# A change to a kernel

A Trainium2 kernel in raw Bass. Each change is traced through the code before it is run; then its result is given, and at the end why.

## The kernel

This version passes the check below. Parts that the changes do not touch are left out, as marked.

~~~python
import math
from contextlib import ExitStack
import concourse.bass as bass
from concourse import mybir
F32 = mybir.dt.float32
F32R = mybir.dt.float32r
BF16 = mybir.dt.bfloat16
F16 = mybir.dt.float16
I32 = mybir.dt.int32
ALU = mybir.AluOpType
ACT = mybir.ActivationFunctionType
AX = mybir.AxisListType.X
N = 1250
R = 125
T = N // R
D = 512
K = D // 128
# ... lines 18 to 21 left out
NP = 16 * WINDOW
CH = [(0, 418), (418, 416), (834, 416)]
class Stage:
# ... lines 25 to 32 left out
    def sb(self, name, shape, dt=F32):
        return self.ctx.enter_context(self.nc.sbuf_tensor(f"{self.name}_{name}", shape, dt))
    def ps(self, name, shape, dt=F32):
        return self.ctx.enter_context(self.nc.psum_tensor(f"{self.name}_{name}", shape, dt))
    def sem(self, name):
        sem = self.ctx.enter_context(self.nc.semaphore(f"{self.name}_{name}"))
        self.sems.append(sem)
        return sem
    def kept_sem(self, name):
        return self.nc.alloc_semaphore(f"{self.name}_{name}")
    def clear(self):
        for sem in self.sems:
            self.nc.sync.sem_clear(sem)
# ... lines 46 to 49 left out
    def __init__(self, eng, sem, base=0):
        self.eng, self.sem, self.base, self.n = eng, sem, base, 0
# ... lines 52 to 61 left out
    c["ident"] = ctx.enter_context(nc.sbuf_tensor("ident", [128, 128], F32))
# ... lines 63 to 65 left out
        filled, made = s.sem("filled"), s.sem("made")
# ... lines 67 to 78 left out
def stage_adjacency(nc, c, src_t, dst_t, dst_rows, A, AT):
    W = WINDOW
# ... lines 81 to 83 left out
    OB, AB = 3, 3
# ... lines 85 to 113 left out
        zeroed = s.sem("zeroed")
# ... lines 115 to 121 left out
        unit_done = s.sem("unit_done")
# ... lines 123 to 147 left out
            dve.tensor_scalar(diag[:], c["ident"][0:G, 0:G], gmin[:, 0:1], float(NP - W), ALU.mult, ALU.min)\
# ... lines 149 to 274 left out
def products3(pe, out, w, x, first, last):
    (wh, wl), (xh, xl) = w, x
    pe.matmul(out, wh, xh, start=first, stop=False)
    pe.matmul(out, wh, xl, start=False, stop=False)
    return pe.matmul(out, wl, xh, start=False, stop=last)
def rows(t, n=R):
    return slice(t * n, (t + 1) * n)
def row_moments(dve, link, x, stats, mv, arrival=lambda t: None):
# ... lines 283 to 289 left out
def inverse_root(dve, link, y, v, r, factor=1.0):
# ... lines 291 to 310 left out
        tp = s.ps("tp", [128, 2, K, 128])
        hp = s.ps("hp", [128, 4, 512])
# ... lines 313 to 319 left out
        turned = s.sem("turned")
        fm_hi = s.sem("fm_hi")
        fm_ready = s.sem("fm_ready")
        wi_hi = s.sem("wi_hi")
        wi_ready = s.sem("wi_ready")
        h_done = s.sem("h_done")
        h_hi = s.sem("h_hi")
# ... lines 327 to 331 left out
        units = [(ch, m) for ch in range(len(CH)) for m in range(K)]
# ... lines 333 to 404 left out
            def turn(t):
                pe.wait_ge(xn_ready, t + 1)
                if t >= 2:
                    pe.wait_ge(fm_ready, t - 1)
                for k in range(K):
                    p = pe.transpose(tp[:, t % 2, k, 0:R], xs[:, t, k * 128:(k + 1) * 128], c["ident"][0:R, 0:R])
                p.then_inc(turned, 1)
# ... lines 412 to 508 left out
        wo = s.sb("wo", [128, 2, K, D], F32R)
# ... lines 510 to 559 left out
        o_done = s.sem("o_done")
# ... lines 561 to 603 left out
                d = dve.tensor_scalar(diag[:, j, :], c["ident"][:], kmx[:, j:j + 1], None, ALU.mult)
# ... lines 605 to 778 left out
            def turn(t):
                pe.wait_ge(q_ready, t + 1)
                if t >= 2:
                    pe.wait_ge(q_lo, t - 1)
                for j in range(K):
                    p = pe.transpose(qt[:, t % 2, j, 0:R], q[:, t, rows(j, 128)], c["ident"][0:R, 0:R])
                p.then_inc(q_turned, 1)
# ... lines 786 to 798 left out
LAYERS = 3
KC = 3 * K
def stage_fuse(nc, c, w_fwd, w_bwd, w_self_t, wc_dram):
    with Stage(nc, "fuse") as s:
# ... lines 803 to 806 left out
        wo = s.sb("wo", [128, 2, 2, D], F32R)
        acc = s.ps("acc", [128, 4, D])
        raw_in = [[s.sem(f"raw_in{b}{i}") for i in range(3)] for b in range(2)]
# ... lines 810 to 819 left out
        U = 2 * K
# ... lines 821 to 825 left out
            def load(l):
                b = l % 2
                w_self = view(w_self_t[l])
                for i, w in enumerate((w_fwd, w_bwd)):
                    sp.dma_start(wx_raw[:, b, i], view(w[l])).then_inc(raw_in[b][i], 16)
                    sp.dma_start(ws_raw[:, b, part_of(i)], w_self[:, part_of(i)]).then_inc(raw_in[b][i], 16)
                sp.dma_start(ws_raw[:, b, own], w_self[:, own]).then_inc(raw_in[b][2], 16)
# ... lines 833 to 888 left out
        def _(dve):
            for what, l, i in all_steps():
# ... lines 891 to 901 left out
                else:
                    for u in range(i * K, (i + 1) * K):
                        dve.wait_ge(hi_o, l * U + u + 1)
# ... lines 905 to 907 left out
        def _(pe):
            for l in range(LAYERS):
                for u in range(U):
# ... lines 911 to 916 left out
                    for k in range(K):
                        p = products3(pe, acc[:, u % 4, :],
                                      (wx[:, 0, i, k, rows(m, 128)], wx[:, 1, i, k, rows(m, 128)]),
                                      (ws[:, 0, K * (1 + i) + k, :], ws[:, 1, K * (1 + i) + k, :]),
                                      k == 0, k == K - 1)
                    p.then_inc(done, 1)
def stage_gnn(nc, c, A, AT, at_dram, wc_dram, ht_dram, h_dram):
    FWD, OWN, BWD = 0, 1, 2
    WB, GB, AB = 3, 3, 3
    with Stage(nc, "gnn") as s:
        hT = s.sb("hT", [128, 2, K, N], F32R)
        z = s.sb("z", [R, 2, T, D], F32R)
        u = s.sb("u", [R, T, D])
        wc = s.sb("wc", [128, 2, 2, K, D], F32R)
        ab = s.sb("ab", [R, AB, T, R], F32R)
        rdeg = s.sb("rdeg", [R, 2, T])
        wp = s.ps("wp", [R, WB, D])
        gp = s.ps("gp", [R, GB, D])
        tp = s.ps("tp", [128, 2, K, 128])
        h_in = [s.sem(f"h_in{j}") for j in range(T // 2)]
        wc_in = [s.sem(f"wc_in{b}") for b in range(2)]
# ... lines 938 to 946 left out
        turned = s.sem("turned")
        h_hi = s.sem("h_hi")
# ... lines 949 to 976 left out
        def _(sp):
# ... lines 978 to 984 left out
            def inputs(j):
                for part in range(2):
                    sp.dma_start(hT[:, part, :, rows(j, 2 * R)].bitcast(F32),
                                 ht_dram[part, :, rows(j, 2 * R)].rearrange("(k p) n -> p k n", p=128))\
                      .then_inc(h_in[j], 16)
            inputs(0)
            weights(0)
            for j in range(1, T // 2):
                inputs(j)
            weights(1)
            sp.dma_start(at_dram, AT[:]).then_inc(at_out, 16)
            for n in range(2, 3 * LAYERS):
                sp.wait_ge(w_done, (n - 1) * T)
                weights(n)
            for t in range(T):
                sp.wait_ge(h_up, t + 1)
                sp.dma_start(h_dram[rows(t), :], u[:, t, :]).then_inc(stored, 16)
            sp.wait_ge(stored, 16 * T)
            sp.wait_ge(at_out, 16)
        @block.tensor
        def _(pe):
            def weigh(l, i, t):
# ... lines 1007 to 1032 left out
            def turn(l, t):
                n = turn_no(l, t)
                pe.wait_ge(summed, sum_no(l, 1, t) + 1)
                if n >= 2:
                    pe.wait_ge(h_lo, n - 1)
                for k in range(K):
                    p = pe.transpose(tp[:, n % 2, k, 0:R], u[:, t, rows(k, 128)], c["ident"][0:R, 0:R])
                p.then_inc(turned, 1)
# ... lines 1041 to 1048 left out
        def _(act):
            def lift(g):
# ... lines 1051 to 1053 left out
                act.activation(ab[:, g % AB], (AT, A)[d][:, :, rows(t)], ACT.Copy).then_inc(a_up, 1)
            def weighed(l, i, t):
                w = weigh_no(l, i, t)
                act.wait_ge(w_done, w + 1)
                if i == OWN:
                    if l:
                        act.wait_ge(turned, turn_no(l - 1, t) + 1)
                    act.activation(u[:, t, :], wp[:, w % WB, :], ACT.Copy).then_inc(own_out, 1)
                else:
                    act.activation(z[:, 0, t, :], wp[:, w % WB, :], ACT.Copy).then_inc(z_hi, 1)
            def high(l, t):
                n = turn_no(l, t)
                act.wait_ge(turned, n + 1)
                act.activation(hT[:, 0, :, rows(t)], tp[:, n % 2, :, 0:R], ACT.Relu).then_inc(h_hi, 1)
# ... lines 1068 to 1076 left out
            for t in range(T):
                act.wait_ge(summed, sum_no(LAYERS - 1, 1, t) + 1)
                act.activation(u[:, t, :], u[:, t, :], ACT.Relu).then_inc(h_up, 1)
        @block.vector
        def _(dve):
            for d, m in enumerate((A, AT)):
                dve.tensor_reduce(rdeg[:, d], m[:, :, 0:N], AX, ALU.add).then_inc(deg, 1)
            dve.wait_ge(deg, 2)
            dve.tensor_scalar(rdeg[:], rdeg[:], 1.0, None, ALU.max).then_inc(deg, 1)
            dve.wait_ge(deg, 3)
            dve.reciprocal(rdeg[:], rdeg[:]).then_inc(deg, 1)
            dve.wait_ge(deg, 4)
            for what, l, i, t in steps():
# ... lines 1090 to 1103 left out
                elif what == "turn":
                    n = turn_no(l, t)
                    dve.wait_ge(h_hi, n + 1)
                    dve.scalar_tensor_tensor(out=hT[:, 1, :, rows(t)], in0=tp[:, n % 2, :, 0:R], scalar=0.0,
# ... lines 1108 to 1119 stand in the diff
    NT = len(terms)
    DEEP = 5
    with Stage(nc, name) as s:
# ... lines 1123 to 1130 left out
        rstd, var, root = (s.sb(n, [R, T]) for n in ("rstd", "var", "root"))
        iota_i = s.sb("iota_i", [R, T, E], I32)
# ... lines 1133 to 1139 stand in the diff
        lgs = s.sb("lgs", [R, T, E])
        lmx = s.sb("lmx", [R, T])
        t1 = s.sb("t1", [R, T, E])
        oh = s.sb("oh", [R, top, T, E])
        sel = s.sb("sel", [R, T, E])
        slots = s.sb("slots", [R, T, E])
        carry = s.sb("carry", [R, T + 1, E])
        mx, sm, id1 = (s.sb(n, [R, T]) for n in ("mx", "sm", "id1"))
        slot_f = s.sb("slot_f", [R, top, T])
# ... lines 1149 to 1154 stand in the diff
        row_e, row_b, left = (s.sb(n, [1, NP]) for n in ("row_e", "row_b", "left"))
        tp = s.ps("tp", [128, 2, K, 128])
        lg = s.ps("lg", [R, T, E])
# ... lines 1158 to 1165 left out
        turned = s.sem("turned")
        fm_hi = s.sem("fm_hi")
        fm_ready = s.sem("fm_ready")
# ... lines 1169 to 1176 left out
        zeroed = s.kept_sem("zeroed")
# ... lines 1178 to 1246 left out
        def _(dve):
# ... lines 1248 to 1321 left out
            dve.sem_inc(sel_ready, 1)
# ... lines 1323 to 1343 left out
            dve.sem_inc(slots_ready, 1)
            link(dve.tensor_tensor(cmp_[:], ends[0:1, :].unsqueeze(1).to_broadcast([1, NP, E]),
# ... lines 1346 to 1351 stand in the diff
            link(dve.tensor_tensor(cmp_[:], cmp_[:], ends[0:1, :].unsqueeze(1).to_broadcast([1, NP, E]), ALU.mult))
            link(dve.tensor_reduce(left[:], cmp_[:], AX, ALU.add))
            link(dve.scalar_tensor_tensor(out=left[:], in0=num[:], scalar=-float(CHUNK), in1=left[:],
                                          op0=ALU.mult, op1=ALU.add))
            link(dve.tensor_scalar(left[:], left[:], CHUNK / 2, 1.0, ALU.is_gt, ALU.add))
            link(dve.tensor_tensor(row_b[:], row_b[:], left[:], ALU.mult))
# ... lines 1358 to 1405 stand in the diff
            with eng.Fori(0, NP // UNROLL) as j:
                for o in range(UNROLL):
                    i = j * UNROLL + o
                    used = eng.value_load(table[0:1, 1, bass.ds(i, 1)], min_val=0, max_val=2)
                    with eng.If(used > 1):
# ... lines 1411 to 1592 stand in the diff
        yt = s.sb("yt", [R, top, T, D])
        xs = s.sb("xs", [R, T, D])
        ex = s.sb("ex", [R, T, D]) if extra is not None else None
        x_in = s.sem("x_in")
        y_in = [s.kept_sem(f"y_in{t}") for t in range(T)]
# ... lines 1598 to 1603 left out
        def _(pool):
            for t in range(T):
                for i in range(top):
                    pool.indirect_dma_start(out=yt[:, i, t, :], out_offset=None, in_=y_dram,
                                            in_offset=bass.IndirectOffsetOnAxis(ap=slot_i[:, i, t:t + 1], axis=0))\
                        .then_inc(y_in[t], 16)
            for t in range(T):
                pool.wait_ge(y_in[t], 16 * top)
# ... lines 1612 to 1645 left out
        tp = s.ps("tp", [128, 2, K, 128])
# ... lines 1647 to 1653 left out
        turned = s.sem("turned")
        scaled = s.sem("scaled")
        fm_hi = s.sem("fm_hi")
        fm_ready = s.sem("fm_ready")
        block = s.block()
        affine = gain is not None
        last = xs if norms % 2 == 0 else xn
# ... lines 1661 to 1737 left out
        tp = s.ps("tp", [128, 4, K, 128])
# ... lines 1739 to 1745 left out
        turned = s.sem("turned")
# ... lines 1747 to 1749 left out
        last = xs if norms % 2 == 0 else xn
# ... lines 1751 to 1810 left out
def stage_heads(nc, c, fm, wq, wk, wv, bq, bk, bv, q_, k_, v_, at_dram, AT):
    with Stage(nc, "heads") as s:
# ... lines 1813 to 1821 left out
        NCH = len(CH)
        per = K * NCH
        units = [(i, m, ch) for m in range(K) for ch in range(NCH) for i in range(2)] + [(2, t, 0) for t in range(T)]
        U = len(units)
# ... lines 1826 to 1891 left out
def stage_attend(nc, c, q_, k_, v_, AT, att):
    PAIRS = 4
# ... lines 1894 to 1911 left out
        units = [(hp, ch, st) for hp in range(PAIRS) for ch in range(len(CH)) for st in range(T)]
        NU = len(units)
# ... lines 1914 to 1987 left out
def stage_att_out(nc, c, att, xn_dram, wo, bo, g1, b1, w1, bf1, w2, bf2, gn, bn, out):
    F = 2
    NCH = len(CH)
# ... lines 1991 to 2012 left out
        tp = s.ps("tp", [128, 2, K, 128])
        x_in = s.sem("x_in")
        v_in = s.sem("v_in")
        raw_in = s.sem("raw_in")
        raw2_in = s.sem("raw2_in")
        w_hi = s.sem("w_hi")
# ... lines 2019 to 2022 left out
        o_done = s.sem("o_done")
# ... lines 2024 to 2027 left out
        turned = s.sem("turned")
# ... lines 2029 to 2196 left out
        raw_in = [s.sem(f"raw_in{i}") for i in range(3)]
        b_in = s.sem("b_in")
        w_hi = s.sem("w_hi")
        w_lo = s.sem("w_lo")
        done = s.sem("done")
        used = s.sem("used")
# ... lines 2203 to 2281 left out
        tp = s.ps("tp", [128, 2, 4, 128])
# ... lines 2283 to 2303 left out
        turned = s.sem("turned")
        t_hi = s.sem("t_hi")
        t_lo = s.sem("t_lo")
        o_done = s.sem("o_done")
# ... lines 2308 to 2363 left out
            def high(n):
                act.wait_ge(f_ready, 2 * n + 2)
                if n >= 2:
                    act.wait_ge(kv_used, n - 1)
                act.activation(f2[:, n % 2, 0], f[:, n % 2].rearrange("p h i c -> p h (i c)"), ACT.Copy).then_inc(f_hi, 1)
# ... lines 2369 to 2432 left out
            def low(t):
                for g in range(2):
                    dve.wait_ge(t_hi, 2 * t + g + 1)
                    dve.tensor_tensor(qT[:, t % 2, 1, 4 * g:4 * g + 4, :], tp[:, g, :, 0:R],
                                      qT[:, t % 2, 0, 4 * g:4 * g + 4, :].bitcast(F32), ALU.subtract).then_inc(t_lo, 1)
# ... lines 2438 to 2465 left out
            def turn(t):
                n = T + t
                for g in range(2):
                    pe.wait_ge(f_ready, 2 * n + 2)
                    if t:
                        pe.wait_ge(t_lo, 2 * (t - 1) + g + 1)
                    for j in range(4):
                        p = pe.transpose(tp[:, g, j, 0:R], f[:, n % 2, 4 * g + j].rearrange("p i c -> p (i c)"),
                                         c["ident"][0:R, 0:R])
                    p.then_inc(turned, 1)
# ... lines 2476 to 2496 left out
        w_hi = s.sem("w_hi")
# ... lines 2498 to 2502 left out
        loads = 1 + (bias is not None)
# ... lines 2504 to 2540 left out
def stage_gelu_hidden(nc, c, fm, w_dram, g2):
    F = 2
    NCH = len(CH)
    U = F * NCH
    with Stage(nc, "shid") as s:
# ... lines 2546 to 2550 left out
        w_hi = s.sem("w_hi")
# ... lines 2552 to 2561 left out
        def _(pe):
            pe.wait_ge(w_lo, 1)
            for u in range(U):
# ... lines 2565 to 2567 left out
                for k in range(K):
                    cols = rows(m, 128)
# ... lines 2570 to 2573 left out
        def _(act):
            act.wait_ge(w_in, 16)
            act.activation(w[:, 0], raw[:], ACT.Copy).then_inc(w_hi, 1)
            for u in range(U):
# ... lines 2578 to 2583 left out
                act.activation(g2[:, 0, m, c0:c0 + cn], val[:, u % 2, 0:cn], ACT.Copy).then_inc(g_hi, 1)
        @block.vector
        def _(dve):
            dve.wait_ge(w_hi, 1)
# ... lines 2588 to 2593 left out
            dve.wait_ge(g_lo, U)
def build(nc, a, out):
    def dram(name, shape, dt=F32):
        return nc.dram_tensor(name, shape, dt).ap()
    x_mixed = dram("x_mixed", [N, D])
    h_dram = dram("h_dram", [N, D])
    ht_dram = dram("ht_dram", [2, D, N])
    wc_dram = dram("wc_dram", [LAYERS, 2, KC * 128, D])
    at_dram = dram("at_dram", [R, T, NP], F16)
    x1, xn1, x2, xn2 = (dram(n, [N, D]) for n in ("x1", "xn1", "x2", "xn2"))
    gnn1, lin1, mix1 = (dram(n, [N, D]) for n in ("gnn1", "lin1", "mix1"))
    x3, xn3, shared = (dram(n, [N, D]) for n in ("x3", "xn3", "shared"))
    with ExitStack() as ctx:
        c = constants(nc, ctx)
        def sb(stack, name, shape, dt=F32, side=None):
            return stack.enter_context(nc.sbuf_tensor(name, shape, dt, side=side))
# ... lines 2610 to 2622 left out
        stage_fuse(nc, c, a["L0_gnn_W_fwd"], a["L0_gnn_W_bwd"], a["L0_gnn_W_self"], wc_dram)
        with ExitStack() as left:
            A = sb(left, "A", [R, T, N], F16)
            AT = sb(left, "AT", [R, T, NP], F16)
            stage_adjacency(nc, c, a["src"], a["dst"], a["dst_rows"], A, AT)
# ... lines 2628 to 2639 stand in the diff
                                slot_i, weight, table, token_dram)
                    if extra is not None:
# ... lines 2642 to 2649 left out
        right, left = ExitStack(), ExitStack()
        fm = sb(right, "fm1", [128, K, N], side="right")
# ... lines 2652 to 2655 left out
        AT = sb(left, "AT1", [R, T, NP], F16)
# ... lines 2657 to 2666 left out
        right, left = ExitStack(), ExitStack()
        fm = sb(right, "fm2", [128, 2, K, N], F32R, side="right")
# ... lines 2669 to 2708 left out
~~~

## The check

Each version is built for the chip and then run in the instruction-level simulator with its race detector on. The run must end, and the outputs must be finite and agree with the reference within bounds. A version can fail by a data race, a semaphore race, a deadlock, NaN or inf, wrong values, a read of memory that it has not written, or a refusal by the build. The simulator fills memory that was never written with NaN and refuses most reads of bytes that still belong to an earlier tile.

## Change 1, to the kernel above

~~~diff
--- before.py
+++ after.py
@@ -1108,12 +1108,12 @@
                                              in1=hT[:, 0, :, rows(t)].bitcast(F32), op0=ALU.max, op1=ALU.subtract)\
                        .then_inc(h_lo, 1)
 E = 8
-SLOT_ROWS = 105
-SLOT_TILES = 4
+SLOT_ROWS = 128
+SLOT_TILES = 2
 CHUNK = SLOT_ROWS * SLOT_TILES
 CHUNKS = -(-N // CHUNK)
 def max_passes(top):
-    return E + top * N // CHUNK
+    return -(-(E + top * N // CHUNK) // 4) * 4
 NEAR = math.log1p(-0.02)
 def stage_route(nc, c, name, terms, gate_t, gate_b, top, x_out, xn_out, fm, slot_i, weight, table, token_dram):
     NP = max_passes(top)
@@ -1133,7 +1133,7 @@
         iota = s.sb("iota", [R, T, E])
         tok = s.sb("tok", [R, T], I32)
         tri = s.sb("tri", [R, R])
-        zero = s.sb("zero", [SLOT_ROWS, (NP + 1) * SLOT_TILES], I32)
+        zero = s.sb("zero", [SLOT_ROWS, (NP + 2) * SLOT_TILES], I32)
         sc = s.sb("sc", [R, T, E])
         ex = s.sb("ex", [R, T, E])
         masked = s.sb("masked", [R, T, E])
@@ -1149,6 +1149,7 @@
         npass = s.sb("npass", [R, E])
         ends = s.sb("ends", [R, E])
         start = s.sb("start", [R, E])
+        passes = s.sb("passes", [1, 1])
         cmp_ = s.sb("cmp", [1, NP, E])
         num_i = s.sb("num_i", [1, NP], I32)
         num = s.sb("num", [1, NP])
@@ -1346,6 +1347,7 @@
                                    num[:].unsqueeze(2).to_broadcast([1, NP, E]), ALU.is_le))
             link(dve.tensor_reduce(row_e[:], cmp_[:], AX, ALU.add))
             link(dve.tensor_scalar(row_b[:], row_e[:], float(E), None, ALU.is_lt))
+            link(dve.tensor_copy(passes[:], ends[0:1, E - 1:E]))
             link(dve.tensor_tensor(ends[:], count, start[:], ALU.add))
             link(dve.tensor_tensor(cmp_[:], iota[0:1, 0:1, :].to_broadcast([1, NP, E]),
                                    row_e[:].unsqueeze(2).to_broadcast([1, NP, E]), ALU.is_equal))
@@ -1358,48 +1360,61 @@
             link(dve.tensor_scalar(row_e[:], row_e[:], float(E - 1), None, ALU.min))
             link(dve.memset(table[:], 0))
             link(dve.tensor_copy(table[0:1, 0, 0:NP], row_e[:]))
+            link(dve.tensor_copy(table[0:1, 1, NP:NP + 1], passes[:]))
             link(dve.tensor_copy(table[0:1, 1, 0:NP], row_b[:]))
 def stage_experts(nc, c, name, top, F, func, w1, w3, w2, xn_dram, token_dram, table, y_dram):
     NP = max_passes(top)
-    FQ = 2
-    NQ = F // (128 * FQ)
-    UNROLL = 1 if NQ % 2 == 0 else 2
-    NF = FQ * NQ
-    U = SLOT_TILES + 2 * NF
-    RING = 4
-    assert U % RING == 0 and NP % UNROLL == 0
+    FQ = 256
+    KF = FQ // 128
+    NQ = F // FQ
+    RAW, SPLIT = 2, 4
+    UNROLL = max(2, SPLIT // NQ)
+    P = SLOT_TILES * NQ
+    TT = (NP + 2) * SLOT_TILES
+    BIAS = 4
+    assert NP % UNROLL == 0 and (UNROLL * NQ) % SPLIT == 0
     with Stage(nc, name) as s:
-        tok = s.sb("tok", [SLOT_ROWS, SLOT_TILES], I32)
-        xg = s.sb("xg", [SLOT_ROWS, SLOT_TILES, D])
-        fm = s.sb("fm", [128, 2, K, CHUNK], F32R)
-        wa_raw = s.sb("wa_raw", [128, 2, 2, K, FQ * 128])
-        wa = s.sb("wa", [128, 2, 2, 2, K, FQ * 128], F32R)
-        wb_raw = s.sb("wb_raw", [128, 2, FQ, D])
-        wb = s.sb("wb", [128, 2, 2, FQ, D], F32R)
-        g = s.sb("g", [128, 2, CHUNK])
-        hv = s.sb("hv", [128, 2, CHUNK])
-        hT = s.sb("hT", [128, 2, 2, CHUNK], F32R)
-        y = s.sb("y", [SLOT_ROWS, SLOT_TILES, D])
-        zero = s.sb("zero", [SLOT_ROWS, SLOT_TILES, D])
+        tok_rows = s.sb("tok_rows", [TT, 128], I32)
+        tok_f = s.sb("tok_f", [TT, 128])
+        tok = s.sb("tok", [128, TT], I32)
+        now = s.sb("now", [128, 2, SLOT_TILES], I32)
+        xg = s.sb("xg", [128, 2, SLOT_TILES, D])
+        fm = s.sb("fm", [128, 2, 2, K, CHUNK], F32R)
+        raw13 = s.sb("raw13", [128, RAW, K, 2 * FQ])
+        raw2 = s.sb("raw2", [128, RAW, KF, D])
+        w13 = s.sb("w13", [128, SPLIT, 2, K, 2 * FQ], F32R)
+        wo = s.sb("wo", [128, SPLIT, 2, KF, D], F32R)
+        g = s.sb("g", [128, 2, FQ])
+        hv = s.sb("hv", [128, 2, FQ])
+        hT = s.sb("hT", [128, 2, 2, KF, 128], F32R)
+        y = s.sb("y", [128, SLOT_TILES, D])
+        hp = s.ps("hp", [128, 2, 2 * FQ])
+        tp = s.ps("tp", [128, 2, 4, 128])
+        xp = s.ps("xp", [128, 2, K, 128])
+        yp = s.ps("yp", [128, SLOT_TILES, D])
+        tok_in = s.sem("tok_in")
+        tok_f_made = s.sem("tok_f_made")
+        tok_turned = s.sem("tok_turned")
+        tok_made = s.sem("tok_made")
+        gathered = [s.kept_sem(f"gathered{b}") for b in range(2)]
+        picked = s.sem("picked")
+        carried = s.sem("carried")
         zeroed = s.sem("zeroed")
-        ring = s.ps("ring", [128, RING, 512])
-        yp = s.ps("yp", [SLOT_ROWS, SLOT_TILES, D])
-        tok_in = s.kept_sem("tok_in")
-        gathered = s.kept_sem("gathered")
-        carried = s.sem("carried")
-        turned = s.sem("turned")
-        fm_hi = s.sem("fm_hi")
-        fm_ready = s.sem("fm_ready")
-        raw_in = [s.sem(f"raw_in{b}") for b in range(2)]
+        x_turned = s.sem("x_turned")
+        x_hi = s.sem("x_hi")
+        x_ready = s.sem("x_ready")
+        raw_in = [s.sem(f"raw_in{b}") for b in range(RAW)]
         w_hi = s.sem("w_hi")
         w_ready = s.sem("w_ready")
-        unit_done = s.sem("unit_done")
+        h_done = s.sem("h_done")
         g_ready = s.sem("g_ready")
         hv_ready = s.sem("hv_ready")
+        h_turned = s.sem("h_turned")
         h_hi = s.sem("h_hi")
         h_ready = s.sem("h_ready")
-        part_used = s.sem("part_used")
-        y_ready = s.sem("y_ready")
+        o_done = s.sem("o_done")
+        y_act = s.sem("y_act")
+        y_dve = s.sem("y_dve")
         y_out = s.kept_sem("y_out")
         block = s.block()
         def passes(eng, body):
@@ -1411,182 +1426,249 @@
                         body(i, o, j, SLOT_TILES)
                     with eng.Else():
                         with eng.If(used > 0):
-                            body(i, o, j, SLOT_TILES // 2)
+                            body(i, o, j, 1)
                     eng.nop()
-        def loads(eng, body, otherwise=None):
+        def loads(eng, body):
             with eng.Fori(0, NP // UNROLL) as j:
                 for o in range(UNROLL):
                     i = j * UNROLL + o
                     used = eng.value_load(table[0:1, 1, bass.ds(i, 1)], min_val=0, max_val=2)
                     with eng.If(used > 0):
-                        body(i, o)
-                    if otherwise is not None:
-                        with eng.Else():
-                            otherwise(i)
+                        body(i, o, j)
                     eng.nop()
-        def rows_leave(eng, copy, i, part):
-            eng.wait_ge(part_used, (i + 1) * NF + 2 * FQ)
-            eng.wait_ge(tok_in, i * 16 + 32)
-            copy(y[:, part, :], yp[:, part, :]).then_inc(y_ready, 1)
+        def through(i, n, tiles):
+            return i * P + (n + 1) * (SLOT_TILES // tiles)
+        def two_before(i, n, tiles):
+            return through(i, n - 2, tiles) if n >= 2 else i * P
+        def slot(q, o, ahead=0):
+            return (o * NQ + q + ahead) % SPLIT
         def raw_total(i, o, j, q):
-            return ((j + (o * NQ + q) // 2 if UNROLL == 2 else i * (NQ // 2) + q // 2) + 1) * 48
-        def use_before(n):
-            return n * FQ + FQ
-        def parity(q, o):
-            return (o * NQ + q) % 2
+            n = (j * (UNROLL * NQ // 2) + (o * NQ + q + 2) // 2) if NQ == 1 else (i * (NQ // 2) + (q + 2) // 2)
+            return (n + 1) * 48
         @block.sync
         def _(sp):
             def load(e, q, b):
                 for j, w in enumerate((w1, w3)):
-                    src = w[bass.ds(e, 1), :, q * FQ * 128:(q + 1) * FQ * 128]
-                    sp.dma_start(wa_raw[:, b, j], src.rearrange("e (k p) f -> p (e k) f", p=128)).then_inc(raw_in[b], 16)
-                src = w2[bass.ds(e, 1), q * FQ * 128:(q + 1) * FQ * 128, :]
-                sp.dma_start(wb_raw[:, b], src.rearrange("e (k p) f -> p (e k) f", p=128)).then_inc(raw_in[b], 16)
-            def body(i, o):
-                e = sp.value_load(table[0:1, 0, bass.ds(i, 1)], min_val=0, max_val=E - 1)
-                after = sp.value_load(table[0:1, 0, bass.ds(i + 1, 1)], min_val=0, max_val=E - 1)
-                for q in range(1, NQ + 1):
-                    sp.wait_ge(w_ready, i * NQ + q + 1)
-                    load(e if q < NQ else after, q % NQ, parity(q, o))
-            load(sp.value_load(table[0:1, 0, 0:1], min_val=0, max_val=E - 1), 0, 0)
+                    src = w[bass.ds(e, 1), :, q * FQ:(q + 1) * FQ]
+                    sp.dma_start(raw13[:, b, :, j * FQ:(j + 1) * FQ], src.rearrange("e (k p) f -> p (e k) f", p=128))\
+                      .then_inc(raw_in[b], 16)
+                src = w2[bass.ds(e, 1), q * FQ:(q + 1) * FQ, :]
+                sp.dma_start(raw2[:, b], src.rearrange("e (k p) f -> p (e k) f", p=128)).then_inc(raw_in[b], 16)
+            def expert(i):
+                return sp.value_load(table[0:1, 0, bass.ds(i, 1)], min_val=0, max_val=E - 1)
+            def body(i, o, j):
+                e = expert(i + 4 // NQ)
+                for q in range(NQ):
+                    sp.wait_ge(w_ready, (i * NQ + q + 2) * 2 + 2)
+                    load(e, q, (o * NQ + q) % RAW)
+            sp.dma_start(tok_rows[:], token_dram.rearrange("(t p) a -> t (p a)", p=128)).then_inc(tok_in, 16)
+            for n in range(4):
+                if n >= RAW:
+                    sp.wait_ge(w_ready, (n - RAW) * 2 + 2)
+                load(sp.value_load(table[0:1, 0, n // NQ:n // NQ + 1], min_val=0, max_val=E - 1), n % NQ, n % RAW)
             loads(sp, body)
+            total = sp.value_load(table[0:1, 1, NP:NP + 1], min_val=1, max_val=NP)
+            if NQ % 2 == 0:
+                for b in range(RAW):
+                    sp.wait_ge(raw_in[b], total * (24 * NQ) + 96)
+            else:
+                for b in range(RAW):
+                    sp.wait_ge(raw_in[b], (total + (1 - b)) // 2 * 48 + 96)
+            sp.nop()
         @block.gpsimd
         def _(pool):
-            def gather(i):
-                for k in range(SLOT_TILES):
-                    pool.indirect_dma_start(out=xg[:, k, :], out_offset=None, in_=xn_dram,
-                                            in_offset=bass.IndirectOffsetOnAxis(ap=tok[:, k:k + 1], axis=0))\
-                        .then_inc(gathered, 16)
-            def tokens(i):
-                return token_dram[bass.ds(i * CHUNK, CHUNK), :].rearrange("(s p) a -> p (s a)", p=SLOT_ROWS)
-            def rows_of(i):
-                return y_dram[bass.ds(i * CHUNK, CHUNK), :].rearrange("(s p) d -> p s d", p=SLOT_ROWS)
-            def body(i, o):
-                pool.wait_ge(turned, (i + 1) * SLOT_TILES + 1)
-                pool.dma_start(tok[:], tokens(i + 1), allow_slow_non_contiguous=True).then_inc(tok_in, 16)
-                pool.wait_ge(tok_in, i * 16 + 32)
+            def gather(b):
+                for u in range(SLOT_TILES):
+                    pool.indirect_dma_start(out=xg[:, b, u, :], out_offset=None, in_=xn_dram,
+                                            in_offset=bass.IndirectOffsetOnAxis(ap=now[:, b, u:u + 1], axis=0))\
+                        .then_inc(gathered[b], 16)
+            def body(i, o, j):
+                pool.wait_ge(x_turned, (i + 1) * SLOT_TILES)
+                pool.tensor_copy(now[:, o % 2, :], tok[:, bass.ds((i + 2) * SLOT_TILES, SLOT_TILES)]).then_inc(picked, 1)
+                pool.wait_ge(picked, i + 1)
                 carry_wait(pool, c, carried, i + 1)
-                gather(i + 1)
-                pool.wait_ge(gathered, (i + 2) * (16 * SLOT_TILES))
-                pool.wait_ge(y_ready, (i + 1) * 2 + 1)
-                pool.dma_start(rows_of(i), y[:]).then_inc(y_out, 16)
-                pool.wait_ge(y_out, i * 16 + 16)
-            def none(i):
-                pool.dma_start(rows_of(i), zero[:]).then_inc(y_out, 16)
-                pool.wait_ge(y_out, i * 16 + 16)
-            pool.dma_start(tok[:], tokens(0), allow_slow_non_contiguous=True).then_inc(tok_in, 16)
-            pool.wait_ge(tok_in, 16)
-            gather(0)
-            pool.wait_ge(zeroed, 2)
-            loads(pool, body, none)
+                gather(o % 2)
+                pool.wait_ge(y_act, i + 2)
+                pool.wait_ge(y_dve, i + 2)
+                pool.dma_start(y_dram[bass.ds(i * CHUNK, CHUNK), :].rearrange("(s p) d -> p s d", p=128), y[:])\
+                    .then_inc(y_out, 16)
+                pool.wait_ge(gathered[o % 2], (j * (UNROLL // 2) + o // 2 + 2) * (16 * SLOT_TILES))
+                pool.wait_ge(y_out, i * 16 + 16 + 1)
+            pool.wait_ge(tok_made, 1)
+            for n in range(2):
+                for u in range(SLOT_TILES):
+                    t = n * SLOT_TILES + u
+                    pool.indirect_dma_start(out=xg[:, n, u, :], out_offset=None, in_=xn_dram,
+                                            in_offset=bass.IndirectOffsetOnAxis(ap=tok[:, t:t + 1], axis=0))\
+                        .then_inc(gathered[n], 16)
+            pool.wait_ge(zeroed, 1)
+            loads(pool, body)
+            total = pool.value_load(table[0:1, 1, NP:NP + 1], min_val=1, max_val=NP)
+            for b in range(2):
+                pool.wait_ge(gathered[b], ((total + (1 - b)) // 2 + 1) * (16 * SLOT_TILES))
+            pool.nop()
         @block.tensor
         def _(pe):
-            def body(i, o, j_, tiles):
-                W, per = tiles * SLOT_ROWS, SLOT_TILES // tiles
-                pe.wait_ge(gathered, (i + 1) * (16 * SLOT_TILES))
-                for u in range(tiles):
-                    pe.wait_ge(fm_ready, i * SLOT_TILES + 1)
+            def turn_x(i, b, u):
+                for k in range(K):
+                    p = pe.transpose(xp[:, u, k, :], xg[:, b, u, rows(k, 128)], c["ident"][:])
+                p.then_inc(x_turned, 1)
+            def body(i, o, j, tiles):
+                per = SLOT_TILES // tiles
+                units = [(q, u) for q in range(NQ) for u in range(tiles)]
+                NU = len(units)
+                def hidden(n):
+                    q, u = units[n]
+                    if n == 0:
+                        pe.wait_ge(x_ready, (i + 1) * SLOT_TILES)
                     if u == 0:
-                        pe.wait_ge(h_ready, i * NF + 1)
+                        pe.wait_ge(w_ready, (i * NQ + q) * 2 + 2)
+                    pe.wait_ge(hv_ready, two_before(i, n, tiles) + 1)
+                    w = slot(q, o)
                     for k in range(K):
-                        p = pe.transpose(ring[:, u, k * 128:k * 128 + SLOT_ROWS], xg[:, u, rows(k, 128)],
-                                         c["ident"][0:SLOT_ROWS, 0:SLOT_ROWS])
-                    p.then_inc(turned, per)
-                def hidden(f):
-                    q, b = f // FQ, parity(f // FQ, o)
-                    if f % FQ == 0:
-                        pe.wait_ge(w_ready, i * NQ + q + 1 + 2)
-                    if f == 0:
-                        pe.wait_ge(fm_ready, (i + 1) * SLOT_TILES + 1)
-                    if f >= 2:
-                        pe.wait_ge(hv_ready, i * NF + f - 1 + 1)
-                    for j in range(2):
-                        for k in range(K):
-                            cols = rows(f % FQ, 128)
-                            p = products3(pe, ring[:, (2 * f + j) % RING, 0:W],
-                                          (wa[:, b, j, 0, k, cols], wa[:, b, j, 1, k, cols]),
-                                          (fm[:, 0, k, 0:W], fm[:, 1, k, 0:W]), k == 0, k == K - 1)
-                        p.then_inc(unit_done, 1)
-                def output(f):
-                    b = parity(f // FQ, o)
-                    pe.wait_ge(h_ready, i * NF + f + 1 + 1)
-                    if f == 0:
-                        pe.wait_ge(y_ready, i * 2 + 1)
-                    for u in range(tiles):
-                        p = products3(pe, yp[:, u, :], (hT[:, f % 2, 0, rows(u, SLOT_ROWS)], hT[:, f % 2, 1, rows(u, SLOT_ROWS)]),
-                                      (wb[:, b, 0, f % FQ, :], wb[:, b, 1, f % FQ, :]), f == 0, f == NF - 1)
-                    p.then_inc(part_used, 1)
-                hidden(0)
-                for f in range(NF):
-                    if f + 1 < NF:
-                        hidden(f + 1)
-                    output(f)
+                        p = products3(pe, hp[:, n % 2, :], (fm[:, o % 2, 0, k, rows(u, 128)], fm[:, o % 2, 1, k, rows(u, 128)]),
+                                      (w13[:, w, 0, k, :], w13[:, w, 1, k, :]), k == 0, k == K - 1)
+                    p.then_inc(h_done, per)
+                def turn(n):
+                    pe.wait_ge(hv_ready, through(i, n, tiles) + 1)
+                    pe.wait_ge(h_ready, two_before(i, n, tiles) + 1)
+                    for f in range(KF):
+                        p = pe.transpose(tp[:, n % 2, f, :], hv[:, n % 2, rows(f, 128)], c["ident"][:])
+                    p.then_inc(h_turned, per)
+                def output(n):
+                    q, u = units[n]
+                    pe.wait_ge(h_ready, through(i, n, tiles) + 1)
+                    if q == 0:
+                        pe.wait_ge(y_act, i + 1)
+                        pe.wait_ge(y_dve, i + 1)
+                    w = slot(q, o)
+                    for f in range(KF):
+                        p = products3(pe, yp[:, u, :], (hT[:, n % 2, 0, f, :], hT[:, n % 2, 1, f, :]),
+                                      (wo[:, w, 0, f, :], wo[:, w, 1, f, :]), q == 0 and f == 0, q == NQ - 1 and f == KF - 1)
+                    p.then_inc(o_done, per)
+                for n in range(NU + 2):
+                    if n < NU:
+                        hidden(n)
+                    if 0 <= n - 1 < NU:
+                        turn(n - 1)
+                    if n >= 2:
+                        output(n - 2)
+                    if n == NU // 2:
+                        for v in range(SLOT_TILES):
+                            if v == 0:
+                                pe.wait_ge(gathered[(o + 1) % 2], (j * (UNROLL // 2) + (o + 1) // 2 + 1) * (16 * SLOT_TILES))
+                                pe.wait_ge(x_ready, (i + 1) * SLOT_TILES)
+                            turn_x(i + 1, (o + 1) % 2, v)
+            pe.wait_ge(tok_f_made, 1)
+            pe.transpose(tp[:, 0].rearrange("p a b -> p (a b)")[:, 0:TT], tok_f[:], c["ident"][0:TT, 0:TT]).then_inc(tok_turned, 1)
+            pe.wait_ge(gathered[0], 16 * SLOT_TILES)
+            for u in range(SLOT_TILES):
+                turn_x(0, 0, u)
+            pe.wait_ge(tok_made, 1)
             passes(pe, body)
         @block.scalar
         def _(act):
-            def split_high(b, total, used):
-                act.wait_ge(raw_in[b], total)
-                act.wait_ge(part_used, used)
-                act.activation(wa[:, b, :, 0], wa_raw[:, b], ACT.Copy).then_inc(w_hi, 1)
-                act.activation(wb[:, b, 0], wb_raw[:, b], ACT.Copy).then_inc(w_hi, 1)
-            def body(i, o, j_, tiles):
-                W, per = tiles * SLOT_ROWS, SLOT_TILES // tiles
-                act.wait_ge(unit_done, i * (2 * NF) + 1)
-                for u in range(tiles):
-                    act.wait_ge(turned, i * SLOT_TILES + (u + 1) * per + 1)
-                    act.activation(fm[:, 0, :, rows(u, SLOT_ROWS)],
-                                   ring[:, u, :].rearrange("p (k n) -> p k n", k=K)[:, :, 0:SLOT_ROWS], ACT.Copy)\
-                       .then_inc(fm_hi, per)
-                for f in range(NF):
-                    b = f % 2
-                    act.wait_ge(unit_done, i * (2 * NF) + 2 * f + 1 + 1)
-                    act.wait_ge(hv_ready, i * NF + max(0, f - 1) + 1)
-                    act.activation(g[:, b, 0:W], ring[:, (2 * f) % RING, 0:W], func).then_inc(g_ready, 1)
-                    act.wait_ge(hv_ready, i * NF + f + 1 + 1)
-                    act.wait_ge(part_used, i * NF + max(0, f - 1) + 2 * FQ)
-                    act.activation(hT[:, b, 0, 0:W], hv[:, b, 0:W], ACT.Copy).then_inc(h_hi, 1)
-                    if f % FQ == 0:
-                        q = f // FQ + 1
-                        split_high(parity(q, o), raw_total(i, o, j_, q), use_before(i * NQ + q))
-                rows_leave(act, lambda to, of: act.activation(to, of, ACT.Copy), i, slice(0, tiles // 2))
-            act.wait_ge(zeroed, 2)
-            split_high(0, 48, FQ)
+            def split_high(part, b, w):
+                if part == 0:
+                    a = act.activation(w13[:, w, 0], raw13[:, b], ACT.Copy)
+                else:
+                    a = act.activation(wo[:, w, 0], raw2[:, b], ACT.Copy)
+                a.then_inc(w_hi, 1)
+            def x_high(b, u):
+                act.activation(fm[:, b, 0, :, rows(u, 128)], xp[:, u], ACT.Copy).then_inc(x_hi, 1)
+            def body(i, o, j, tiles):
+                per = SLOT_TILES // tiles
+                units = [(q, u) for q in range(NQ) for u in range(tiles)]
+                NU = len(units)
+                def high(n):
+                    act.wait_ge(h_turned, through(i, n, tiles) + 1)
+                    act.wait_ge(o_done, two_before(i, n, tiles) + BIAS)
+                    act.activation(hT[:, n % 2, 0], tp[:, n % 2, 0:KF, :], ACT.Copy).then_inc(h_hi, per)
+                for n, (q, u) in enumerate(units):
+                    act.wait_ge(h_done, through(i, n, tiles))
+                    act.wait_ge(hv_ready, two_before(i, n, tiles) + 1)
+                    act.activation(g[:, n % 2, :], hp[:, n % 2, 0:FQ], func).then_inc(g_ready, per)
+                    if n:
+                        high(n - 1)
+                    if n == NU // 2:
+                        for v in range(SLOT_TILES):
+                            act.wait_ge(x_turned, (i + 1) * SLOT_TILES + v + 1)
+                            x_high((o + 1) % 2, v)
+                    if n == NU - 1:
+                        high(n)
+                    for part in ((0, 1) if tiles == 1 else (u,)):
+                        act.wait_ge(raw_in[(o * NQ + q) % RAW], raw_total(i, o, j, q))
+                        act.wait_ge(o_done, i * P + 2 * q - 2 + BIAS)
+                        split_high(part, (o * NQ + q) % RAW, slot(q, o, 2))
+                act.wait_ge(o_done, through(i, NU - 1, tiles) + BIAS)
+                act.wait_ge(y_out, i * 16 + 1)
+                if tiles == 1:
+                    act.activation(y[:, 0, 0:FQ], yp[:, 0, 0:FQ], ACT.Copy).then_inc(y_act, 1)
+                else:
+                    act.activation(y[:, 0, :], yp[:, 0, :], ACT.Copy).then_inc(y_act, 1)
+            for n in range(2):
+                act.wait_ge(raw_in[n], 48)
+                for part in range(2):
+                    split_high(part, n, n)
+            for u in range(SLOT_TILES):
+                act.wait_ge(x_turned, u + 1)
+                x_high(0, u)
+            act.wait_ge(zeroed, 1)
             passes(act, body)
         @block.vector
         def _(dve):
+            dve.wait_ge(tok_in, 16)
+            dve.tensor_copy(tok_f[:], tok_rows[:]).then_inc(tok_f_made, 1)
+            dve.wait_ge(tok_turned, 1)
+            dve.tensor_copy(tok[:], tp[:, 0].rearrange("p a b -> p (a b)")[:, 0:TT]).then_inc(tok_made, 1)
             dve.memset(y[:], 0.0).then_inc(zeroed, 1)
-            dve.memset(zero[:], 0.0).then_inc(zeroed, 1)
-            for sem in (turned, unit_done, hv_ready, h_ready, fm_ready, y_ready, carried):
+            for sem in (hv_ready, h_ready, h_turned, y_act, y_dve, y_out, carried):
                 dve.sem_inc(sem, 1)
-            dve.sem_inc(w_ready, 2)
-            dve.sem_inc(part_used, 2 * FQ)
-            def split_low(b, made):
+            dve.sem_inc(o_done, BIAS)
+            def split_low(part, b, w, made):
                 dve.wait_ge(w_hi, made)
-                dve.tensor_tensor(wa[:, b, :, 1], wa_raw[:, b], wa[:, b, :, 0].bitcast(F32), ALU.subtract)
-                dve.tensor_tensor(wb[:, b, 1], wb_raw[:, b], wb[:, b, 0].bitcast(F32), ALU.subtract).then_inc(w_ready, 1)
-            def body(i, o, j_, tiles):
-                W, per = tiles * SLOT_ROWS, SLOT_TILES // tiles
-                for u in range(tiles):
-                    dve.wait_ge(fm_hi, i * SLOT_TILES + (u + 1) * per)
-                    dve.tensor_tensor(fm[:, 1, :, rows(u, SLOT_ROWS)],
-                                      ring[:, u, :].rearrange("p (k n) -> p k n", k=K)[:, :, 0:SLOT_ROWS],
-                                      fm[:, 0, :, rows(u, SLOT_ROWS)].bitcast(F32), ALU.subtract).then_inc(fm_ready, per)
-                for f in range(NF):
-                    b = f % 2
-                    dve.wait_ge(g_ready, i * NF + f + 1)
-                    dve.wait_ge(unit_done, i * (2 * NF) + 2 * f + 2 + 1)
-                    dve.wait_ge(h_ready, i * NF + max(0, f - 1) + 1)
-                    dve.tensor_tensor(hv[:, b, 0:W], g[:, b, 0:W], ring[:, (2 * f + 1) % RING, 0:W], ALU.mult)\
-                       .then_inc(hv_ready, 1)
-                    dve.wait_ge(h_hi, i * NF + f + 1)
-                    dve.tensor_tensor(hT[:, b, 1, 0:W], hv[:, b, 0:W], hT[:, b, 0, 0:W].bitcast(F32), ALU.subtract)\
-                       .then_inc(h_ready, 1)
-                    if f % FQ == 0:
-                        q = f // FQ + 1
-                        split_low(parity(q, o), (i * NQ + q + 1) * 2)
-                rows_leave(dve, dve.tensor_copy, i, slice(tiles // 2, tiles))
-            dve.wait_ge(zeroed, 2)
-            split_low(0, 2)
+                if part == 0:
+                    d = dve.tensor_tensor(w13[:, w, 1], raw13[:, b], w13[:, w, 0].bitcast(F32), ALU.subtract)
+                else:
+                    d = dve.tensor_tensor(wo[:, w, 1], raw2[:, b], wo[:, w, 0].bitcast(F32), ALU.subtract)
+                d.then_inc(w_ready, 1)
+            def x_low(b, u):
+                dve.tensor_tensor(fm[:, b, 1, :, rows(u, 128)], xp[:, u],
+                                  fm[:, b, 0, :, rows(u, 128)].bitcast(F32), ALU.subtract).then_inc(x_ready, 1)
+            def body(i, o, j, tiles):
+                per = SLOT_TILES // tiles
+                units = [(q, u) for q in range(NQ) for u in range(tiles)]
+                NU = len(units)
+                def low(n):
+                    dve.wait_ge(h_hi, through(i, n, tiles))
+                    dve.tensor_tensor(hT[:, n % 2, 1], tp[:, n % 2, 0:KF, :], hT[:, n % 2, 0].bitcast(F32), ALU.subtract)\
+                       .then_inc(h_ready, per)
+                for n, (q, u) in enumerate(units):
+                    dve.wait_ge(g_ready, through(i, n, tiles))
+                    dve.wait_ge(h_turned, two_before(i, n, tiles) + 1)
+                    dve.tensor_tensor(hv[:, n % 2, :], g[:, n % 2, :], hp[:, n % 2, FQ:], ALU.mult).then_inc(hv_ready, per)
+                    if n:
+                        low(n - 1)
+                    if n == NU // 2:
+                        for v in range(SLOT_TILES):
+                            dve.wait_ge(x_hi, (i + 1) * SLOT_TILES + v + 1)
+                            x_low((o + 1) % 2, v)
+                    if n == NU - 1:
+                        low(n)
+                    for part in ((0, 1) if tiles == 1 else (u,)):
+                        split_low(part, (o * NQ + q) % RAW, slot(q, o, 2), (i * NQ + q + 2) * 2 + part + 1)
+                dve.wait_ge(o_done, through(i, NU - 1, tiles) + BIAS)
+                dve.wait_ge(y_out, i * 16 + 1)
+                if tiles == 1:
+                    dve.tensor_copy(y[:, 0, FQ:], yp[:, 0, FQ:]).then_inc(y_dve, 1)
+                else:
+                    dve.tensor_copy(y[:, 1, :], yp[:, 1, :]).then_inc(y_dve, 1)
+            for n in range(2):
+                for part in range(2):
+                    split_low(part, n, n, 2 * n + part + 1)
+            for u in range(SLOT_TILES):
+                dve.wait_ge(x_hi, u + 1)
+                x_low(0, u)
             passes(dve, body)
 def stage_combine(nc, c, name, top, x_dram, y_dram, slot_i, weight, extra, out):
     with Stage(nc, name) as s:
@@ -2628,12 +2710,12 @@
             stage_gnn(nc, c, A, AT, at_dram, wc_dram, ht_dram, h_dram)
         def experts(layer, top, F, func, terms, gate, gate_b, w1, w3, w2, x_sum, xn, extra, dst):
             slots = max_passes(top) * CHUNK
-            token_dram = dram(f"token{layer}", [slots + CHUNK, 1], I32)
+            token_dram = dram(f"token{layer}", [slots + 2 * CHUNK, 1], I32)
             y_dram = dram(f"y{layer}", [slots, D])
             with ExitStack() as left:
                 slot_i = sb(left, f"slot{layer}", [R, top, T], I32)
                 weight = sb(left, f"weight{layer}", [R, top, T])
-                table = sb(left, f"table{layer}", [1, 2, max_passes(top) + 1], I32)
+                table = sb(left, f"table{layer}", [1, 2, max_passes(top) + 4], I32)
                 with ExitStack() as inner:
                     fm = sb(inner, f"fm_route{layer}", [128, 2, K, N], F32R)
                     stage_route(nc, c, f"route{layer}", terms, gate, gate_b, top, x_sum, xn, fm,
~~~

### Trace

1. Hunks in order.
- Constants: `SLOT_ROWS` 128, `SLOT_TILES` 2, `CHUNK` 256; `max_passes` is rounded up to a multiple of 4 (top 1: 8+4=12; top 2: 8+9=17, so 20).
- `zero` in the route stage gets `(NP + 2) * SLOT_TILES` columns.
- New `passes` [1,1], copied from `ends[0:1, E-1:E]` before `ends` is overwritten, then into `table[0, 1, NP]`.
- `stage_experts` is rewritten: new SBUF tensors, PSUM `hp`, `tp`, `xp`, `yp`, new semaphores, weights four deep (`SPLIT`), `none()` and the experts' `zero` removed.
- `build`: `token_dram` gets `slots + 2*CHUNK` rows, `table` gets `NP + 4` columns.

2. Space. PSUM: `hp` 2×2 KiB, `tp` 2×2 KiB, `xp` 2×2 KiB, `yp` 2×2 KiB, 8 banks exactly. SBUF per partition: `xg` 8, `fm` 16, `raw13` 16, `raw2` 8, `w13` 64, `wo` 32, `g` 2, `hv` 2, `hT` 4, `y` 4, small ones under 2: about 158 KiB, well below 208. `TT` is 28 or 44, a legal partition count. Each matmul output is 512 fp32, one bank.

3. Index ranges. `expert(i + 4 // NQ)` reaches column NP+3 at most, inside `NP + 4`, zeroed by `memset(table[:], 0)`. `tok[:, ds((i+2)*2, 2)]` at i = NP−1 ends at column 2·NP+4 = `TT`. `token_dram` has (NP+2)·256 = `TT`·128 rows, matching both `zero` and `tok_rows`. The zeroing DMA is left out. Bounds hold.

4. Is `tp` bank 0 shared safely with the token transpose? PE writes it after `tok_f_made`, DVE reads after `tok_turned`, and `pe.wait_ge(tok_made, 1)` stands before `passes`. That wait closes it.

5. `y_out` as a DMA semaphore with a bias. `dve.sem_inc(y_out, 1)` is issued after the memset of `y` is dispatched, so it is not ordered by `zeroed`; the first `y` DMA follows `y_dve >= 2`, which is later on DVE. Values run 1, 17, 33; waits are `i*16 + 1` and `i*16 + 17`, with one DMA in flight. The Trainium skill, "DMA: Bandwidth & Descriptors", says such a semaphore must be 0 at first DMA use. The passing code biased only compute semaphores. Whether the builder or detector refuses this is not printed; it stays a possible fault.

6. Weight counts, tiles = 2, pass 0, taking NQ = 2 (F is left out). Prologue: SP loads n = 0,1, then n = 2 after `w_ready >= 2`, n = 3 after 4. ACT unit (0,0) waits `raw_in[0] >= raw_total` = (0+1+1)·48 = 96, the second load of that buffer. SP body q = 0 waits `w_ready >= 6`, both parts of unit 2 split, before refilling `raw[0]`. Slot `slot(q, o, 2)` was last used by unit m−2; the wait `o_done >= i*P + 2q − 2 + 4` means 2(m−1) outputs, which covers unit m−2. At i = 0, q = 0 it is 2, met by `BIAS`. For tiles = 1, q = 1, the wait is for i·P outputs, the previous pass. Counts agree.

7. Deadlock check on `if n == NU // 2`. PE order for NU = 4: hidden0; hidden1, turn0; hidden2, turn1, output0, turn_x. ACT at n = 2: g2, high(1), then waits `x_turned >= 3`. output0 needs `h_ready >= 2` from low(0), done at DVE n = 1. turn1 needs `hv_ready >= 3`, also n = 1. No cycle. For NU = 1: PE hidden0, turn_x; ACT g0, x_high, high(0); DVE hv0, x_low, low(0). It advances.

8. `gathered`. At i = 0, o = 0 PE waits `gathered[1] >= 32` (prologue); at i = 1, `gathered[0] >= 64`, after Pool's pass 0 gather. Pool overwrites `xg[:, 0]` after `x_turned >= 2`, the prologue's transposes. `now[:, b]` is rewritten only after Pool's own `gathered[o % 2]` wait two passes before. With UNROLL = 4, o = 3 gives (2j+3)·32 at i+1 = 4j+4, the (2j+3)-th fill of buffer 0. Correct.

9. `fm[:, (o+1) % 2]` is overwritten after `x_turned` of a transpose issued after every matmul of pass i−1 that read it; matmuls complete in program order, so that increment covers them. `xp` is rewritten after `x_ready >= (i+1)*2`.

10. ACT and DVE on one bank. `hp[:, n%2]`: DVE waits `g_ready`, after ACT's read. `tp`: DVE waits `h_hi`. `xp[:, u]`: DVE waits `x_hi`. `yp` with tiles = 2: ACT reads bank u = 0, DVE bank u = 1, disjoint. All ordered or apart.

11. `yp` with tiles = 1. ACT: `act.wait_ge(o_done, through(...) + BIAS)`, `act.wait_ge(y_out, i*16 + 1)`, then reads `yp[:, 0, 0:FQ]`. DVE: the same two waits, then `dve.tensor_copy(y[:, 0, FQ:], yp[:, 0, FQ:])`. `yp[:, 0, :]` is one 2 KiB bank on all 128 partitions. Does anything order the two reads? DVE's last wait on ACT is `w_hi` in `split_low`, raised by `split_high`, which precedes ACT's `y` copy. ACT waits on nothing DVE does after its copy until `y_out` of the next pass. The two are unordered. The Trainium skill, "PSUM — Partial Sum Buffer", states that ScalarE and VectorE reads of one bank and quadrant collide even at disjoint columns. The old code, with two tiles in its short branch, split by `slice(0, tiles // 2)` into separate banks.

12. Is the branch reached? `left` is count+start − 256·num, and `used` is 1 when `left <= CHUNK/2` = 128. It happens when an expert's last pass holds at most 128 tokens. With top 2 the mean count is about 312, a remainder near 56; with top 1 the mean is about 156 with spread. Over 8 experts per layer, a pass with `used == 1` is close to certain. The routing data is not printed.

13. Removed `none()`. Unused rows of `y_dram` stay unwritten. The combine gathers by `slot_i`, which names rows of used passes; `y` is memset, so the second tile of a short pass is finite. A check of the whole indirect source for NaN would show only in the later combine stage.

14. Final waits. SP, NQ even: loads per buffer are total·NQ/2 + 2, times 48 gives total·24·NQ + 96, as written. Pool: buffer 0 gets 1 + ⌈total/2⌉ fills, matching `(total + 1)//2 + 1`. These rest on `passes` being the pass total; the line that first writes `ends` is left out, though its comparison with `num` treats it as a cumulative pass count.

15. Weighing. First in time is the biased `y_out` (step 5), possible only. The unordered ACT and DVE reads of `yp` bank 0 (step 11) stand on every schedule once a one-tile pass runs, which step 12 makes very likely. The unwritten `y_dram` rows come later and are only possible. The forecast is a PSUM bank conflict in the experts stage.

Verdict before the run: it fails with a data race (chance of passing: 22 in 100).

### Result

The version failed with a data race.

~~~text
PsumBankConflict: PSUM bank conflict (core 0): DVE READ(experts0_yp) and the earlier Activation READ(experts0_yp) both use PSUM bank 6, partitions 0-31, and nothing orders them: the earlier instruction is Activation instruction #391 and engine DVE is only synchronized with Activation instructions through #390.
Prior Instruction I-11355 : ACT Activation wait:S[experts0_y_out]>=R[Activation_tmp_11352] out=[dt.float32@experts0_y_set:[[1024, 128], [1, 256]]] in=[dt.float32@experts0_yp_set:[[1024, 128], [1, 256]], 0, 1, 0] func=ActivationFunctionType.Copy  update:S[experts0_y_act]++1
Current Instruction I-11903 : DVE TensorCopy wait:S[experts0_y_out]>=R[DVE_tmp_11900] out=[dt.float32@experts0_y_set+256:[[1024, 128], [1, 256]]] in=[dt.float32@experts0_yp_set+256:[[1024, 128], [1, 256]]]  update:S[experts0_y_dve]++1
~~~

## Trying a fix

Step 11 found it: I-11355 and I-11903 are the one-tile copies of `yp[:, 0, 0:FQ]` and `yp[:, 0, FQ:]`, both in PSUM bank 6. DVE knows Activation through #390, and the copy is #391. DVE must wait for that copy's `y_act` increment.

~~~diff
--- before.py
+++ after.py
@@ -1661,4 +1661,5 @@
                 dve.wait_ge(y_out, i * 16 + 1)
                 if tiles == 1:
+                    dve.wait_ge(y_act, i + 2)
                     dve.tensor_copy(y[:, 0, FQ:], yp[:, 0, FQ:]).then_inc(y_dve, 1)
                 else:
~~~

`y_act` starts at 1 and rises once per pass, so `i + 2` counts exactly this pass's ACT copy. That copy waits for `o_done` and the previous `y_out`, never for DVE's copy, so no cycle arises. ACT's next increment follows Pool's wait on `y_dve` and is ordered. The other shared banks already have waits. Left over are the biased `y_out` and the unwritten `y_dram` rows, which the first fault may have hidden. Chance of passing: 73 in 100.

The patched version stopped with an error in the simulator.

~~~text
RuntimeError: Attempt to update semaphore #109 experts0_y_out in software dma but it must start at 0 and instead its value is 1
~~~

### A second try, on top of the first

The run shows no bank conflict now: the first fault is gone, and one that it hid appears. The conflict came before Pool's first store of `y`, since that store waits for `y_act` and `y_dve`. The new message names `experts0_y_out`, value 1 where a software DMA demands 0. The 1 is `dve.sem_inc(sem, 1)` in the change's loop, whose list includes `y_out`; step 5 left this open. Without the bias, `i * 16 + 1` becomes `i * 16`, and pass 0 would wait for zero, which the other printed waits avoid. `picked` supplies the order: Pool raises it to `i + 1` after pass `i - 1` waited for its store, and before Pool waits for pass `i`'s copies. No other semaphore in that list is printed as a DMA's.

~~~diff
--- before.py
+++ after.py
@@ -1494,5 +1494,5 @@
                     .then_inc(y_out, 16)
                 pool.wait_ge(gathered[o % 2], (j * (UNROLL // 2) + o // 2 + 2) * (16 * SLOT_TILES))
-                pool.wait_ge(y_out, i * 16 + 16 + 1)
+                pool.wait_ge(y_out, i * 16 + 16)
             pool.wait_ge(tok_made, 1)
             for n in range(2):
@@ -1602,5 +1602,5 @@
                         split_high(part, (o * NQ + q) % RAW, slot(q, o, 2))
                 act.wait_ge(o_done, through(i, NU - 1, tiles) + BIAS)
-                act.wait_ge(y_out, i * 16 + 1)
+                act.wait_ge(picked, i + 1)
                 if tiles == 1:
                     act.activation(y[:, 0, 0:FQ], yp[:, 0, 0:FQ], ACT.Copy).then_inc(y_act, 1)
@@ -1623,5 +1623,5 @@
             dve.tensor_copy(tok[:], tp[:, 0].rearrange("p a b -> p (a b)")[:, 0:TT]).then_inc(tok_made, 1)
             dve.memset(y[:], 0.0).then_inc(zeroed, 1)
-            for sem in (hv_ready, h_ready, h_turned, y_act, y_dve, y_out, carried):
+            for sem in (hv_ready, h_ready, h_turned, y_act, y_dve, carried):
                 dve.sem_inc(sem, 1)
             dve.sem_inc(o_done, BIAS)
@@ -1659,5 +1659,5 @@
                         split_low(part, (o * NQ + q) % RAW, slot(q, o, 2), (i * NQ + q + 2) * 2 + part + 1)
                 dve.wait_ge(o_done, through(i, NU - 1, tiles) + BIAS)
-                dve.wait_ge(y_out, i * 16 + 1)
+                dve.wait_ge(picked, i + 1)
                 if tiles == 1:
                     dve.wait_ge(y_act, i + 2)
~~~

`y_out` starts at 0 and holds `i * 16 + 16` after each store. `picked` reaches `i + 1` without ACT's or DVE's copy of pass `i`, so no cycle arises, and its next increment follows Pool's waits for both copies. The first store had not run before, so later passes, the end totals and the rows of `y_dram` that `none()` used to fill are still untested. Chance of passing: 73 in 100.

The patched version passed the check.

The pass confirms both repairs: `y_act` orders the half copies, and `picked` replaces waits on a `y_out` that now starts at 0. It cures both faults and keeps the rewrite; the patched version was not run on a chip. Given up is the overlap of the two half copies in a one-tile pass. `picked` also makes both copies follow Pool's copy into `now` and its wait for the gather issued in the previous pass, more order than `y` needs.

## Why change 1 failed

The deciding rule, from the Trainium skill, "PSUM — Partial Sum Buffer": two engines on one bank and quadrant at once collide, reads and disjoint columns included. On a chip, overlapping reads give status 1004 and wrong data. Before the change, `slice(0, tiles // 2)` and `slice(tiles // 2, tiles)` gave each engine whole tiles. The second rule, from "DMA: Bandwidth & Descriptors": a DMA's semaphore is 0 at first use; `y_out` was formerly unbiased.

The trace in hindsight. Step 11 decided the first run. One clause there is false: ACT waits on nothing from DVE "until `y_out` of the next pass". In the next pass `high(0)` already waits on `h_turned`, which PE raises only after a new `hv_ready` from DVE. That comes after ACT's copy, so the finding stands.

Step 5 named the rule that stopped the first try but left it open. Its "Values run 1, 17, 33" could not come about, since the first store was refused. Step 15 put this fault "First in time"; the refusal comes at the first store, which waits for both copies of pass 0. The conflict was reported before it, so pass 0 itself took the one-tile branch.

Step 12 guessed at unprinted routing data; the conflict shows that a one-tile pass runs. Step 13's unwritten `y_dram` rows did no harm: the patched version passes without `none()`. Steps 3, 6 and 14 rested on left-out lines, and the pass agrees with their counts for the inputs run; `F` is not printed, so it does not show that step 6's `NQ = 2` ran.

To carry over. When a change splits a PSUM evacuation between ScalarE and VectorE, in a short branch too, check that the two slices lie in different 2 KiB banks or different 32-partition quadrants, or that a semaphore orders them; an unordered split by columns inside one bank and quadrant can collide. When it biases semaphores, check that each one that counts a software DMA (issued by GpSimd) is still 0 at its first DMA use.
